# A change to a kernel

A Trainium2 kernel in raw Bass. Each change is traced through the code before it is run; then its result is given, and at the end why.

## The inputs

From the reference program:

~~~python
kernel_name = 'mk_conv_seq_d4_conv_nhwc768_r2_ee526c'
~~~

The reference program's inputs, by name, type and shape:

~~~text
x: float32 [2, 64, 64, 384]
L0_conv_w1: float32 [2, 8, 48, 48]
L0_conv_b1: float32 [2, 8, 48]
L0_conv_w2: float32 [2, 8, 48, 48]
L0_conv_b2: float32 [2, 8, 48]
L1_conv_ln1_g: float32 [384]
L1_conv_ln1_b: float32 [384]
L1_conv_ln2_g: float32 [384]
L1_conv_ln2_b: float32 [384]
L1_conv_w1: float32 [2, 8, 48, 48]
L1_conv_b1: float32 [2, 8, 48]
L1_conv_w2: float32 [2, 8, 48, 48]
L1_conv_b2: float32 [2, 8, 48]
L1_conv_mlp_w1: float32 [384, 1536]
L1_conv_mlp_b1: float32 [1536]
L1_conv_mlp_w2: float32 [1536, 384]
L1_conv_mlp_b2: float32 [384]
L2_conv_w1r: float32 [48, 48]
L2_conv_w1i: float32 [48, 48]
L2_conv_b1: float32 [48, 2]
L2_conv_w2r: float32 [48, 48]
L2_conv_w2i: float32 [48, 48]
L2_conv_b2: float32 [48, 2]
L3_conv_w1: float32 [8, 48, 48, 2]
L3_conv_b1: float32 [8, 48, 2]
L3_conv_w2: float32 [8, 48, 48, 2]
L3_conv_b2: float32 [8, 48, 2]
~~~

## The kernel

This version passes the check below. Parts that the changes do not touch are left out, as marked.

~~~python
from contextlib import ExitStack
import concourse.bass as bass
from concourse import mybir
ALU = mybir.AluOpType
ACT = mybir.ActivationFunctionType
F32 = mybir.dt.float32
F32R = mybir.dt.float32r
P = 128
BATCH, SIDE, CHANNELS = 2, 64, 384
BLOCKS, BLOCK = 8, 48
PAIR = 2 * BLOCK
PAIRS = CHANNELS // PAIR
HALF = SIDE // 2
HIDDEN = 4 * CHANNELS
KC, HC = CHANNELS // P, HIDDEN // P
TOKENS = 4 * P
# ... lines 17 to 25 left out
SPAN = BATCH * HALF
CHAN = 8
CHUNKS = BLOCK // CHAN
ROWCHUNK = 8
ROWCHUNKS = SIDE // ROWCHUNK
# ... lines 31 to 39 stand in the diff
SECOND, BIAS = ROWS, ROWS + PAIR
W_COLS = BIAS + 1
MINUS = W_COLS
# ... lines 43 to 50 stand in the diff
        starts = [sum(sizes[:n]) for n in range(len(sizes))]
        self.groups = list(zip(starts, sizes))
        self.n = len(sizes)
        self.f1_at = [0, 1, 3, 5, 7, 8] if self.full else [0, 1, 3, 4, 6, 7]
        self.f5_at = [2, 3, 4, 5, 6, 7] if self.full else [1, 2, 3, 4, 5, 6]
    def column(self, slot):
# ... lines 57 to 66 stand in the diff
    return LAYER[g // BLOCKS]
def groups_before(g):
    return sum(LAYER[n // BLOCKS].n for n in range(g))
def shrunk_before(g):
    return sum(LAYER[n // BLOCKS].n for n in range(g) if LAYER[n // BLOCKS].shrink)
def buffer_of(unit):
    return unit % 3 if unit < 2 * PAIRS else (unit - 2 * PAIRS) % 3
def uses_before(unit):
    return sum(buffer_of(n) == buffer_of(unit) for n in range(unit))
# ... lines 76 to 82 left out
        body(i, False)
    body(count - 1, True)
def first_of(i):
    return isinstance(i, int) and i == 0
# ... lines 87 to 93 stand in the diff
        def sbr(name, shape):
            return ctx.enter_context(nc.sbuf_tensor(name, shape, F32R))
        def sem(name):
            return ctx.enter_context(nc.semaphore(name))
        after = [nc.dram_tensor(f"after_{n}", (BATCH, SIDE * SIDE, CHANNELS), F32).ap() for n in range(4)]
        layer_in = [x, after[0], after[2], after[3]]
        layer_out = [after[0], after[1], after[3], out]
        const = sb("const", [P, C_COLS])
        lnrow = sb("lnrow", [P, 2, CHANNELS])
        colp = sb("colp", [P, HC + 2 * KC])
# ... lines 104 to 109 stand in the diff
        eps = sb("eps", [P, 1])
        counts = sb("counts", [P, 4])
        w1h = sbr("w1h", [P, KC * HIDDEN])
        xs = [sb("xs0", [P, SIDE, PAIR])]
        with ExitStack() as scope:
            def sb(name, shape, dtype=F32):
                return scope.enter_context(nc.sbuf_tensor(name, shape, dtype))
# ... lines 117 to 123 stand in the diff
            zf = sb("zf", [P, 2, COLS * SIDE])
# ... lines 125 to 131 stand in the diff
                return scope.enter_context(nc.sbuf_tensor(name, shape, dtype))
            om = sb("om", [P, 2, 4, CHANNELS])
            mth = sb("mth", [P, 2, KC, TOKENS], F32R)
            with nc.sbuf_tensor("w1raw", [P, KC * HIDDEN], F32) as w1raw:
                pass
            w1l = sb("w1l", [P, KC * HIDDEN], F32R)
            b2row = sb("b2row", [P, CHANNELS])
# ... lines 139 to 168 stand in the diff
        w1_loaded, w1_low = sem("w1_loaded"), sem("w1_low")
        w2_loaded, w2_high, w2_low = sem("w2_loaded"), sem("w2_high"), sem("w2_low")
        m_loaded = [sem("m_loaded0"), sem("m_loaded1")]
        m_stored = [sem("m_stored0"), sem("m_stored1")]
        st2_done, mv2_ready, rs2_step, rstd2_ready = sem("st2_done"), sem("mv2_ready"), sem("rs2_step"), sem("rstd2_ready")
        xh_ready, skip_ready = sem("xh_ready"), sem("skip_ready")
        turned, mt_ready, mt_high, mt_low = sem("turned"), sem("mt_ready"), sem("mt_high"), sem("mt_low")
        mm1_done, g_ready, g_high, g_low = sem("mm1_done"), sem("g_ready"), sem("g_high"), sem("g_low")
        mm2_done, om_ready = sem("mm2_done"), sem("om_ready")
        def basis(col, width=P):
            return const[:, col:col + width]
        ident = basis(C_ID)
        LOADS = 16 * BATCH * PARTS
# ... lines 182 to 188 left out
        def channels(g, k):
            first = g % 2 * BLOCK + k * CHAN
            return xs[buffer_of(g // 2)][:, :, first:first + CHAN].rearrange("p h c -> p c h")
        def tile_view(a, n):
            return a.rearrange("b (n j p) c -> p (b n) j c", p=P, j=4)[:, bass.ds(n, 1)].rearrange("p o j c -> p (o j) c")
        block = ctx.enter_context(nc.Block())
        @block.sync
# ... lines 196 to 203 stand in the diff
                             ).then_inc(x_loaded[buffer_of(unit)], 16)
            def load_unit(unit):
                for part in range(PARTS):
                    for b in range(BATCH):
                        load_rows(unit, b, part)
            def store_unit(unit):
                for part in range(PARTS):
                    sp.wait_ge(res_ready, ROWCHUNKS * (2 * unit + 1) + PART_ROWS // ROWCHUNK * (part + 1))
                    for b in range(BATCH):
                        sp.dma_start(image(layer_out[unit // PAIRS], b, part * PART_ROWS, PART_ROWS, unit),
                                     xs[buffer_of(unit)][b * SIDE:(b + 1) * SIDE,
                                                         part * PART_ROWS:(part + 1) * PART_ROWS, :]
                                     ).then_inc(stored[buffer_of(unit)], 16)
            def wait_stored(unit):
                sp.wait_ge(stored[buffer_of(unit)], LOADS * (uses_before(unit) + 1))
            def split_loads():
                for m in range(WPARTS):
                    if m:
                        sp.wait_ge(wpart_high, m)
                    sp.dma_start(wraw[:, :], w1[m // 2 * P:(m // 2 + 1) * P, m % 2 * WPART:(m % 2 + 1) * WPART]
# ... lines 224 to 231 stand in the diff
                        sp.dma_start(w2raw[:, :].rearrange("p (k n) -> p k n", k=HC),
                                     w2.rearrange("(k p) n -> p k n", p=P)).then_inc(w2_loaded, 16)
                    store_unit(unit)
                    if unit == 2 * PAIRS - 3:
                        wait_stored(unit)
                        sp.dma_start(w1raw[:, :].rearrange("p (k n) -> p k n", k=KC),
                                     w1.rearrange("(k p) n -> p k n", p=P)).then_inc(w1_loaded, 16)
# ... lines 239 to 245 stand in the diff
                wait_stored(2 * PAIRS - 1)
                for r in range(2):
                    sp.dma_start(xm[:, r], tile_view(after[1], r)).then_inc(m_loaded[r], 16)
                sp.dma_start(b2row[:, :], b2.partition_broadcast(P)).then_inc(s_wts, 16)
                def body(i, last):
                    for r in range(2):
                        if last and r == 1:
                            for n in range(2):
                                sp.wait_ge(m_stored[n], 16 * (TILES // 2 - 1))
# ... lines 255 to 257 left out
                        sp.wait_ge(om_ready, 4 * (r + 1) + i * 8)
                        sp.dma_start(tile_view(after[2], 2 * i + r), om[:, r]).then_inc(m_stored[r], 16)
                        if not last:
                            sp.dma_start(xm[:, r], tile_view(after[1], 2 * i + (2 + r))).then_inc(m_loaded[r], 16)
                iterate(sp, TILES // 2, body)
                for r in range(2):
                    sp.wait_ge(m_stored[r], 16 * TILES // 2)
                load_rows(2 * PAIRS, 1, PARTS - 1)
            sp.dma_start(const[:, 0:C_ID], consts[:, 0:C_ID]).then_inc(s_first, 16)
            for n in range(2):
                sp.dma_start(xs[0][n * SIDE:(n + 1) * SIDE, :, 0:BLOCK], image(x, n, 0, SIDE, 0)[:, :, 0:BLOCK]
# ... lines 269 to 292 stand in the diff
        @block.tensor
        def _(pe):
# ... lines 295 to 302 stand in the diff
                    pe.wait_ge(z_ready, n - 1)
                for c in range(CHAN):
                    for a in range(2):
                        mm = pe.matmul(ps[a * SIDE:(a + 1) * SIDE, F1_BANKS[n % 2], c * SPAN:(c + 1) * SPAN],
                                       xn[:, n % RING, c, :], basis(C_D1 + a * SPAN, SPAN), start=True, stop=True)
                mm.then_inc(f1_done, 1)
            def f2(g, t):
                L = layer_of(g)
                if t == 0:
                    pe.wait_ge(z_ready, CHUNKS * (g + 1))
                    if g == 0:
                        pe.wait_ge(s_const, 16)
                        pe.wait_ge(gap_clear, 1)
                start, size = L.groups[t]
                for n in range(size):
                    slot, col = L.column(start + n)
                    for a in range(2):
                        mm = pe.matmul(ps[a * SIDE:a * SIDE + BLOCK, F2_BANK, n * L.kh:(n + 1) * L.kh],
                                       z[:, g % 2, slot, :], basis(col + a * SIDE, L.kh), start=True, stop=True)
                mm.then_inc(f2_done, 1)
            def m1(g, t):
                L = layer_of(g)
# ... lines 325 to 329 left out
                width = L.groups[t][1] * L.kh
                for rows in (slice(0, SIDE), slice(SIDE, ROWS)):
                    mm = pe.matmul(ps[rows, M1_BANK, 0:width], w[unit % 2][0:MIX, g % 2, rows],
                                   zf[0:MIX, n % 2, 0:width], start=True, stop=True)
                mm.then_inc(m1_done, 1)
            def m2(g, t):
                L = layer_of(g)
                n = groups_before(g) + t
                pe.wait_ge(h_ready, n + 1)
                if n >= 1:
                    pe.wait_ge(u_ready, n)
                mix = w[g // 2 % 2]
                start, size = L.groups[t]
                for c in range(size):
                    for a in range(2):
                        col = SECOND + a * BLOCK if start + c < SPAN else (MINUS, SECOND)[a]
                        mm = pe.matmul(ps[a * L.kh:(a + 1) * L.kh, M2_BANK, c * BLOCK:(c + 1) * BLOCK],
# ... lines 347 to 364 stand in the diff
                mm.then_inc(f5_done, 1)
            def f6(g, k):
                n = ROWCHUNKS * g + k
                if k == 0:
# ... lines 369 to 379 stand in the diff
                for k in range(CHUNKS):
                    f1(first, k)
                for g in range(first, last):
                    L = layer_of(g)
                    for t in range(L.n):
# ... lines 385 to 388 left out
                        done, k = rows_at(g, t)
# ... lines 390 to 401 left out
                m1(g, layer_of(g).n - 1)
                for k in range(1, 4):
                    f6(g - 1, k)
                m2(g, layer_of(g).n - 1)
                f6(g - 1, 4)
# ... lines 407 to 413 stand in the diff
                if k == 0:
                    pe.wait_ge(xh_ready, 4 * (r + 1) + i * 8)
                if k >= 2:
                    pe.wait_ge(mt_ready, KC * r + k - 1 + i * (2 * KC))
                for j in range(4):
                    mm = pe.transpose(ps[:, TURN_BANKS[k % 2], j * P:(j + 1) * P],
                                      xh[:, r, j, k * P:(k + 1) * P], ident)
                mm.then_inc(turned, 1)
            def token_mlp():
                def first(r, i, n):
                    if n == 0:
                        pe.wait_ge(mt_low, KC * (r + 1) + i * (2 * KC))
# ... lines 426 to 429 left out
                    for k in range(KC):
                        at = slice(k * HIDDEN + n * P, k * HIDDEN + (n + 1) * P)
                        for m, (a, b) in enumerate([(w1h, mth), (w1h, mtl), (w1l, mth)]):
                            mm = pe.matmul(ps[:, MM1_BANKS[n % 2], :], a[:, at], b[:, r, k, :],
                                           start=k == 0 and m == 0, stop=k == KC - 1 and m == 2)
                    mm.then_inc(mm1_done, 1)
                def second(r, i, n):
# ... lines 437 to 441 left out
                    at = slice(n * CHANNELS, (n + 1) * CHANNELS)
                    for j in range(4):
                        part = slice(j * P, (j + 1) * P)
                        for m, (a, b) in enumerate([(gh, w2h), (gh, w2l), (gl, w2h)]):
                            mm = pe.matmul(ps[:, MM2_BANKS[j], 0:CHANNELS], a[:, n % 4, part], b[:, at],
# ... lines 447 to 469 left out
        @block.scalar
        def _(act):
            def f1(g, k):
                n = CHUNKS * g + k
                act.wait_ge(f1_done, n + 1)
# ... lines 475 to 495 stand in the diff
                act.wait_ge(m1_done, n + 1)
# ... lines 497 to 520 stand in the diff
                    for t in range(L.n):
                        if t:
                            m1(g, t - 1)
                        elif g > first:
# ... lines 525 to 533 stand in the diff
                        if g == 1 and 1 <= t <= WPARTS:
                            split(t - 1)
# ... lines 536 to 545 stand in the diff
                               bias=colp[:, HC + KC + k:HC + KC + k + 1]).then_inc(mt_ready, 1)
            def token_mlp():
                def first(r, i, n):
                    act.wait_ge(mm1_done, HC * r + n + 1 + i * (2 * HC))
                    wait_past(act, g_low, HC * r + n - 1 + i * (2 * HC))
                    act.activation(g[:, n % 2, :], ps[:, MM1_BANKS[n % 2], :], ACT.Gelu,
                                   bias=colp[:, n:n + 1]).then_inc(g_ready, 1)
                    act.wait_ge(g_ready, HC * r + n + 1 + i * (2 * HC))
                    act.activation(gh[:, n % 4, :], g[:, n % 2, :], ACT.Copy).then_inc(g_high, 1)
# ... lines 555 to 563 left out
                for n in range(HC):
                    at = slice(n * CHANNELS, (n + 1) * CHANNELS)
# ... lines 566 to 574 left out
        def _(dve):
            def m2(g, t):
                L = layer_of(g)
                dve.wait_ge(m2_done, groups_before(g) + t + 1)
                start, size = L.groups[t]
                to = u[0:2 * L.kh, g % 2, :, start:start + size]
                data = ps[0:2 * L.kh, M2_BANK, 0:size * BLOCK]
                turned = data.rearrange("p (s c) -> p c s", c=BLOCK)
                if L.shrink:
                    part = clamp[0:2 * L.kh, 0:size * BLOCK]
                    dve.tensor_scalar(part, data, LAMBDA, -LAMBDA, ALU.min, ALU.max).then_inc(clamped, 1)
# ... lines 586 to 593 stand in the diff
                if L.norm and k == 0:
                    dve.wait_ge(sum_ready, CHUNKS * (g - BLOCKS + 1))
                dve.wait_ge(f6_done, n + 1)
# ... lines 597 to 629 stand in the diff
                    dve.wait_ge(wpart_high, WPARTS)
                low, raw, high = (a[:, :].rearrange("p (k n) -> p k n", k=KC)[:, :, n * P:(n + 1) * P]
                                  for a in (w1l, w1raw, w1h))
# ... lines 633 to 642 stand in the diff
                        done, k = rows_at(g, t)
                        if done >= first and k is not None:
                            f6(done, k)
                        if t:
                            m2(g, t - 1)
# ... lines 648 to 654 stand in the diff
                            split_first(L.n * (g - last + 2) + t - 4)
                g = last - 1
                for k in range(1, 4):
                    f6(g - 1, k)
                m2(g, layer_of(g).n - 1)
# ... lines 660 to 683 left out
            def split_second(n):
                dve.wait_ge(w2_high, n + 1)
                at = slice(n * CHANNELS, (n + 1) * CHANNELS)
# ... lines 687 to 720 left out
            dve.memset(ps[HALF:SIDE, F2_BANK, :], 0.0).then_inc(gap_clear, 1)
# ... lines 722 to 725 left out
            dve.memset(ps[HALF:SIDE, F2_BANK, :], 0.0).then_inc(gap_clear, 1)
            spectral(*SEGMENTS[2])
        @block.gpsimd
        def _(pool):
            pool.memset(power[:, :], -0.5).then_inc(rs_step, 1)
# ... lines 731 to 743 stand in the diff
                real = C_SIGN + (2 if gelu else 1)
                pool.tensor_scalar(row[:, :, SECOND:imag], one[:, :, SECOND:imag], const[0:ROWS, real:real + 1], None,
                                   ALU.mult).then_inc(w_ready, 1)
                if gelu:
                    pool.tensor_scalar(row[:, :, imag:BIAS], one[:, :, imag:BIAS],
                                       const[0:ROWS, C_SIGN + 3:C_SIGN + 4], None, ALU.mult).then_inc(w_ready, 1)
                else:
                    pool.tensor_copy(row[:, :, imag:BIAS], one[:, :, imag:BIAS]).then_inc(w_ready, 1)
                pool.tensor_copy(row[:, :, BIAS:W_COLS], one[:, :, BIAS:W_COLS]).then_inc(w_ready, 1)
                pool.tensor_scalar(row[:, :, MINUS:W_ALL], one[:, :, imag:BIAS], const[0:ROWS, C_SIGN + 4:C_SIGN + 5],
                                   None, ALU.mult).then_inc(w_ready, 1)
            def turn(g, k):
                unit = g // 2
                if k == 0:
                    if g == 0:
                        pool.wait_ge(x_first, 16 * BATCH)
                    elif g % 2 == 0 or unit == 0:
                        pool.wait_ge(x_loaded[buffer_of(unit)], LOADS * (uses_before(unit) + 1))
                n = CHUNKS * g + k
                if n >= RING:
                    pool.wait_ge(f1_done, n - RING + 1)
# ... lines 765 to 786 stand in the diff
                with pool.Fori(0, TILES // 2) as i:
                    root2(0, i)
                    root2(1, i)
            def spectral(first, last):
                for g in range(first, last):
                    for k in range(CHUNKS):
                        if layer_of(g).norm:
# ... lines 794 to 807 stand in the diff
            for k in range(ROWCHUNKS):
# ... lines 809 to 814 stand in the diff
def host_constants():
    import numpy as np
    n, f = np.arange(SIDE), 2 * np.pi / SIDE
    half = np.arange(HALF)
    col = np.stack([np.cos(f * np.outer(n, half)), -np.sin(f * np.outer(n, half))], 1)
    col[:, 1, 0] = (-1.0) ** n
    d1 = np.einsum("wak,bd->bwakd", col, np.eye(BATCH)).reshape(P, 2 * SPAN)
# ... lines 822 to 824 left out
    d6 = np.einsum("akw,bd->akbdw", inv, np.eye(BATCH)).reshape(P, P)
    c, s = np.cos(f * np.outer(n, n)), np.sin(f * np.outer(n, n))
    o = np.zeros((SIDE, SIDE))
    d2 = np.block([[c, -s], [s, c]])
    d2a, d2b = np.block([[c, -s], [o, o]]), np.block([[o, o], [c, -s]])
    d5 = np.block([[c, s], [-s, c]])
    d5h = np.concatenate([d5[0:HALF], d5[SIDE:SIDE + HALF], np.zeros((SIDE, P))], 0)
    sign = np.ones((P, 5))
    sign[SIDE:SIDE + BLOCK, 0] = -1
# ... lines 834 to 840 stand in the diff
    t = np.zeros((BLOCKS, ROWS, W_COLS), np.float32)
    for row in range(2):
        rows = slice(row * SIDE, row * SIDE + BLOCK)
        for to in range(2):
            t[:, rows, to * SIDE:to * SIDE + BLOCK] = w1[row ^ to]
            t[:, rows, SECOND + to * BLOCK:SECOND + (to + 1) * BLOCK] = w2[row ^ to]
# ... lines 847 to 852 stand in the diff
    import concourse.bacc as bacc
    from concourse.bass_utils import run_bass_kernel_spmd
    a = {k: np.asarray(t) for k, t in inputs.items()}
    def all_blocks(t):
        return np.broadcast_to(t, (BLOCKS,) + t.shape)
    spectral = np.stack([
# ... lines 859 to 864 left out
        pack_spectral([a["L3_conv_w1"][..., n] for n in range(2)], [a["L3_conv_b1"][..., n] for n in range(2)],
                      [a["L3_conv_w2"][..., n] for n in range(2)], [a["L3_conv_b2"][..., n] for n in range(2)], 1.0)])
    arrays = {
# ... lines 868 to 873 stand in the diff
        "w1": a["L1_conv_mlp_w1"],
        "w2": a["L1_conv_mlp_w2"],
        "b2": a["L1_conv_mlp_b2"],
# ... lines 877 to 884 left out
~~~

## The check

Each version is built for the chip and then run in the instruction-level simulator with its race detector on. The run must end, and the outputs must be finite and agree with the reference within bounds. A version can fail by a data race, a semaphore race, a deadlock, NaN or inf, wrong values, a read of memory that it has not written, or a refusal by the build. The simulator fills memory that was never written with NaN and refuses most reads of bytes that still belong to an earlier tile. The race detector takes semaphore waits and drains, with what follows from them, as order. Queue order serves between TensorE's matmuls and transposes, except in the row-tile case below; on another engine it does not order a compute instruction's write after an earlier compute instruction's read, whatever the distance. It also counts as data races, when nothing orders them, two engines on one PSUM bank and 32-partition quadrant, reads included; two matmuls from different row tiles of one tiling mode into one bank and quadrant; and two Pool instructions in which different Q7 cores both read or both write the same 16 partitions, the cores being counted from each operand's start partition. A wait on an engine's compute instruction covers its earlier compute instructions. Most reads of SBUF or PSUM bytes last written under another tensor's name are refused, padding included.

## Change 1, to the kernel above

~~~diff
--- before.py
+++ after.py
@@ -31,9 +31,10 @@
 PARTS = 4
 PART_ROWS = SIDE // PARTS
 COLS = 8
-RING = 3
-(C_D1, C_ID, C_D2, C_D2A, C_D2B, C_D5, C_D5H, C_D6A, C_D6B) = [P * n for n in range(9)]
-C_SIGN = 9 * P
+RING = CHUNKS
+STATS = PAIRS + 1
+(C_D1, C_ID, C_D2, C_D2A, C_D2B, C_D5, C_D5H, C_D6) = [P * n for n in range(8)]
+C_SIGN = 8 * P
 C_COLS = C_SIGN + 5
 ROWS = ONE_ROW + 1
 MIX = SIDE + BLOCK
@@ -43,8 +44,8 @@
 W_ALL = W_COLS + BLOCK
 W_STEPS = 6
 class Layer:
-    def __init__(self, index, kh, forward, act, shrink, norm):
-        self.index, self.kh, self.forward = index, kh, forward
+    def __init__(self, index, kh, forward, inverse, act, shrink, norm):
+        self.index, self.kh, self.forward, self.inverse = index, kh, forward, inverse
         self.act, self.shrink, self.norm = act, shrink, norm
         self.full = kh == SIDE
         sizes = [6, 8, 8, 8, 8, 8, 8, 6, 6] if self.full else [8] * 8
@@ -57,10 +58,10 @@
         if slot >= SPAN:
             return slot - SPAN, C_D2B
         return slot, C_D2A if slot < BATCH else C_D2
-LAYER = [Layer(0, SIDE, 1.0, ACT.Relu, True, False),
-         Layer(1, HALF, 1.0 / SIDE, ACT.Gelu, False, True),
-         Layer(2, SIDE, 1.0 / SIDE, ACT.Relu, True, False),
-         Layer(3, SIDE, 1.0 / SIDE, ACT.Relu, True, False)]
+LAYER = [Layer(0, SIDE, 1.0, 1.0 / SIDE, ACT.Relu, True, False),
+         Layer(1, HALF, 1.0 / SIDE, 1.0, ACT.Gelu, False, True),
+         Layer(2, SIDE, 1.0 / SIDE, 1.0, ACT.Relu, True, False),
+         Layer(3, SIDE, 1.0 / SIDE, 1.0, ACT.Relu, True, False)]
 SEGMENTS = [(0, BLOCKS), (BLOCKS, 2 * BLOCKS), (2 * BLOCKS, 4 * BLOCKS)]
 UNITS = LAYERS * PAIRS
 def layer_of(g):
@@ -87,7 +88,7 @@
 def wait_past(engine, semaphore, value):
     if not isinstance(value, int) or value > 0:
         engine.wait_ge(semaphore, value)
-def build(nc, x, consts, spectral, ln1, cols, w1, w2, b2, out):
+def build(nc, x, consts, spectral, lncols, ln1, cols, w1, w2, b2, out):
     with ExitStack() as ctx:
         def sb(name, shape):
             return ctx.enter_context(nc.sbuf_tensor(name, shape, F32))
@@ -104,6 +105,8 @@
         stat = sb("stat", [P, 4, 6])
         mv = sb("mv", [P, SIDE, 2])
         rstd = sb("rstd", [P, SIDE])
+        shift = sb("shift", [P, SIDE])
+        lncol = sb("lncol", [P, 2, BLOCKS])
         mv2 = sb("mv2", [P, 2, 4, 2])
         rstd2 = sb("rstd2", [P, 2, 4])
         power = sb("power", [P, 1])
@@ -117,7 +120,7 @@
             xs.extend([sb("xs1", [P, SIDE, PAIR]), sb("xs2", [P, SIDE, PAIR])])
             with nc.sbuf_tensor("wraw", [P, WPART], F32) as wraw:
                 pass
-            st = sb("st", [P, SIDE, PAIRS, 6])
+            st = sb("st", [P, SIDE, STATS, 6])
             xn = sb("xn", [P, RING, CHAN, SIDE])
             z = sb("z", [P, 2, SPAN, BLOCK])
             u = sb("u", [P, 2, BLOCK, SPAN + BATCH])
@@ -125,7 +128,7 @@
             h = sb("h", [P, 2, COLS * SIDE])
             clamp = sb("clamp", [P, COLS * BLOCK])
             v = sb("v", [P, 2, SIDE, BLOCK])
-            wstage = sb("wstage", [P, 2, W_COLS])
+            wstage = sb("wstage", [P, 2, 2, W_COLS])
             w = [sb(f"w{n}", [P, 2, W_ALL]) for n in range(2)]
         with ExitStack() as scope:
             def sb(name, shape, dtype=F32):
@@ -139,30 +142,33 @@
             g = sb("g", [P, 2, TOKENS])
             sb("rest", [P, SIDE * PAIR - KC * HIDDEN - CHANNELS - 2 * TOKENS])
             xm = sb("xm", [P, 2, 4, CHANNELS])
+            mt = sb("mt", [P, KC, TOKENS])
+            sb("rest2", [P, SIDE * STATS * 6 + RING * CHAN * SIDE - 2 * 4 * CHANNELS - KC * TOKENS])
             with nc.sbuf_tensor("w2raw", [P, KC * HIDDEN], F32) as w2raw:
                 pass
             w2l = sb("w2l", [P, KC * HIDDEN], F32R)
             w2h = sb("w2h", [P, KC * HIDDEN], F32R)
             gl = sb("gl", [P, 4, TOKENS], F32R)
             xh = sb("xh", [P, 2, 4, CHANNELS])
-            mt = sb("mt", [P, KC, TOKENS])
             mtl = sb("mtl", [P, 2, KC, TOKENS], F32R)
             gh = sb("gh", [P, 4, TOKENS], F32R)
         ps = ctx.enter_context(nc.psum_tensor("ps", [P, 8, 512], F32))
         F1_BANKS, F6_BANKS = (0, 1), (6, 7)
         F2_BANK, M1_BANK, M2_BANK, F5_BANK = 2, 3, 4, 5
+        LAST_BANKS = (F5_BANK, M1_BANK)
         TURN_BANKS, MM1_BANKS, MM2_BANKS = (6, 7), (4, 5), (0, 1, 2, 3)
         s_first, s_const, s_wts = sem("s_first"), sem("s_const"), sem("s_wts")
         x_loaded = [sem(f"x_loaded{n}") for n in range(3)]
         stored = [sem(f"stored{n}") for n in range(3)]
         x_first = sem("x_first")
-        w_loaded, w_ready = sem("w_loaded"), sem("w_ready")
+        w_loaded, w_ready = [sem("w_loaded0"), sem("w_loaded1")], sem("w_ready")
         f1_done, f2_done, m1_done, m2_done = sem("f1_done"), sem("f2_done"), sem("m1_done"), sem("m2_done")
         f5_done, f6_done = sem("f5_done"), sem("f6_done")
         z_ready, zf_ready, h_ready = sem("z_ready"), sem("zf_ready"), sem("h_ready")
         clamped, u_ready, v_ready = sem("clamped"), sem("u_ready"), sem("v_ready")
         res_ready, gap_clear, u_clear = sem("res_ready"), sem("gap_clear"), sem("u_clear")
-        centred, scaled, xn_ready, sum_ready = sem("centred"), sem("scaled"), sem("xn_ready"), sem("sum_ready")
+        centred, xn_ready, rows_ready, sum_ready = sem("centred"), sem("xn_ready"), sem("rows_ready"), sem("sum_ready")
+        gained, zf_part, u_part, col_ready = sem("gained"), sem("zf_part"), sem("u_part"), sem("col_ready")
         xt_ready = sem("xt_ready")
         st_done, mv_ready, rs_step, rstd_ready = sem("st_done"), sem("mv_ready"), sem("rs_step"), sem("rstd_ready")
         wpart_loaded, wpart_high = sem("wpart_loaded"), sem("wpart_high")
@@ -196,8 +202,11 @@
         def _(sp):
             def load_weights(unit):
                 layer, i = unit // PAIRS, unit % PAIRS
-                sp.dma_start(wstage[0:ROWS, :, :],
-                             spectral[layer].rearrange("(g k) p n -> p g k n", k=2)[:, i]).then_inc(w_loaded, 16)
+                if unit >= 2:
+                    sp.wait_ge(w_ready, W_STEPS * (unit - 1))
+                sp.dma_start(wstage[0:ROWS, unit % 2, :, :],
+                             spectral[layer].rearrange("(g k) p n -> p g k n", k=2)[:, i]
+                             ).then_inc(w_loaded[unit % 2], 16)
             def load_rows(unit, b, part):
                 sp.dma_start(xs[buffer_of(unit)][b * SIDE:(b + 1) * SIDE, part * PART_ROWS:(part + 1) * PART_ROWS, :],
                              image(layer_in[unit // PAIRS], b, part * PART_ROWS, PART_ROWS, unit)
@@ -224,8 +233,7 @@
                                  ).then_inc(wpart_loaded, 16)
             def units(first, last):
                 for unit in range(first, last):
-                    if unit + 2 < last:
-                        sp.wait_ge(w_ready, W_STEPS * (unit + 2))
+                    if unit + 2 < UNITS:
                         load_weights(unit + 2)
                     if unit == 2 * PAIRS - 1:
                         sp.wait_ge(f2_done, groups_before(2 * BLOCKS))
@@ -239,7 +247,7 @@
                     elif unit + 3 < last:
                         wait_stored(unit)
                         if unit < PAIRS:
-                            sp.wait_ge(st_done, SIDE * (unit + 1))
+                            sp.wait_ge(st_done, SIDE * (unit + 1 if unit < PAIRS - 1 else STATS))
                         load_unit(unit + 3)
             def token_mlp_moves():
                 wait_stored(2 * PAIRS - 2)
@@ -269,24 +277,21 @@
                              ).then_inc(x_first, 16)
             sp.dma_start(const[:, C_ID:], consts[:, C_ID:]).then_inc(s_const, 16)
             load_weights(0)
+            load_weights(1)
             for n in range(2):
                 sp.dma_start(xs[0][n * SIDE:(n + 1) * SIDE, :, BLOCK:PAIR], image(x, n, 0, SIDE, 0)[:, :, BLOCK:PAIR]
                              ).then_inc(x_loaded[0], 16 * PARTS)
             load_unit(1)
-            sp.wait_ge(w_ready, W_STEPS)
-            load_weights(1)
             load_unit(2)
             sp.dma_start(lnrow[:, :, :], ln1.rearrange("a c -> (a c)").partition_broadcast(P)
                          .rearrange("p (a c) -> p a c", a=2)).then_inc(s_wts, 16)
+            sp.dma_start(lncol[:, :, :], lncols).then_inc(s_wts, 16)
             sp.dma_start(colp[:, :], cols).then_inc(s_wts, 16)
             split_loads()
             units(0, 2 * PAIRS)
             token_mlp_moves()
-            load_weights(2 * PAIRS)
             load_unit(2 * PAIRS + 1)
             load_unit(2 * PAIRS + 2)
-            sp.wait_ge(w_ready, W_STEPS * (2 * PAIRS + 1))
-            load_weights(2 * PAIRS + 1)
             units(2 * PAIRS, 4 * PAIRS)
             for unit in range(4 * PAIRS - 3, 4 * PAIRS):
                 wait_stored(unit)
@@ -295,8 +300,10 @@
             def f1(g, k):
                 L = layer_of(g)
                 n = CHUNKS * g + k
-                if L.norm:
-                    pe.wait_ge(xn_ready, n - CHUNKS * BLOCKS + 1)
+                if L.norm and g == BLOCKS:
+                    pe.wait_ge(rows_ready, SIDE)
+                elif L.norm:
+                    pe.wait_ge(xn_ready, n - CHUNKS * (BLOCKS + 1) + 1)
                 else:
                     pe.wait_ge(xt_ready, n + 1 - (CHUNKS * BLOCKS if L.index > 1 else 0))
                 if n >= 2:
@@ -347,18 +354,18 @@
                                        h[0:ROWS, n % 2, c * L.kh:(c + 1) * L.kh],
                                        mix[0:ROWS, g % 2, col:col + BLOCK], start=True, stop=True)
                 mm.then_inc(m2_done, 1)
-            def f5(g, k):
+            def f5(g, k, bank=F5_BANK, reuse=1):
                 L = layer_of(g)
                 n = CHUNKS * g + k
                 if k == 0:
                     pe.wait_ge(u_ready, groups_before(g + 1))
                     if L.norm and g % BLOCKS < 2:
                         pe.wait_ge(u_clear, 2)
-                if n >= 1:
-                    pe.wait_ge(v_ready, n)
+                if n >= reuse:
+                    pe.wait_ge(v_ready, n + 1 - reuse)
                 for c in range(CHAN):
                     for a in range(2):
-                        mm = pe.matmul(ps[a * SIDE:(a + 1) * SIDE, F5_BANK, c * SIDE:(c + 1) * SIDE],
+                        mm = pe.matmul(ps[a * SIDE:(a + 1) * SIDE, bank, c * SIDE:(c + 1) * SIDE],
                                        u[0:2 * L.kh, g % 2, k * CHAN + c, BATCH * a:BATCH * a + SPAN],
                                        const[0:2 * L.kh, (C_D5 if L.full else C_D5H) + a * SIDE:][:, 0:SIDE],
                                        start=True, stop=True)
@@ -369,11 +376,10 @@
                     pe.wait_ge(v_ready, CHUNKS * (g + 1))
                 if n >= 2:
                     pe.wait_ge(res_ready, n - 1)
-                col = C_D6A if g < BLOCKS else C_D6B
                 rows = slice(k * ROWCHUNK, (k + 1) * ROWCHUNK)
                 for a in range(2):
                     mm = pe.matmul(ps[a * SIDE:(a + 1) * SIDE, F6_BANKS[n % 2], 0:ROWCHUNK * BLOCK],
-                                   basis(col + a * SIDE, SIDE), v[:, g % 2, rows, :].rearrange("p h c -> p (h c)"),
+                                   basis(C_D6 + a * SIDE, SIDE), v[:, g % 2, rows, :].rearrange("p h c -> p (h c)"),
                                    start=True, stop=True)
                 mm.then_inc(f6_done, 1)
             def spectral(first, last):
@@ -407,7 +413,7 @@
                 for k in range(CHUNKS):
                     if k < 3:
                         f6(g - 1, 5 + k)
-                    f5(g, k)
+                    f5(g, k, LAST_BANKS[k % 2], 2)
                 for k in range(ROWCHUNKS):
                     f6(g, k)
             def turn(r, i, k):
@@ -475,21 +481,37 @@
                 act.activation(z[:, g % 2, :, k * CHAN:(k + 1) * CHAN],
                                ps[:, F1_BANKS[n % 2], :].rearrange("p (c s) -> p s c", s=SPAN),
                                ACT.Copy, scale=layer_of(g).forward).then_inc(z_ready, 1)
-            def gain(n):
-                if n == 0:
-                    act.wait_ge(s_wts, 32)
-                act.wait_ge(scaled, n + 1)
-                for c in range(CHAN):
-                    data, channel = xn[:, n % RING, c, :], n * CHAN + c
-                    ins = act.activation(data, data, ACT.Identity, scale=lnrow[:, 0, channel:channel + 1],
-                                         bias=lnrow[:, 1, channel:channel + 1])
-                ins.then_inc(xn_ready, 1)
+            def normalise_row(r):
+                if r == 0:
+                    act.wait_ge(f1_done, CHUNKS * BLOCKS)
+                    act.wait_ge(x_loaded[buffer_of(PAIRS)], LOADS * (uses_before(PAIRS) + 1))
+                if r % ROWCHUNK == 0:
+                    act.wait_ge(rstd_ready, r // ROWCHUNK + 1)
+                act.activation(xn[:, :, :, r], xs[buffer_of(PAIRS)][:, r, 0:BLOCK].rearrange("p (k c) -> p k c", c=CHAN),
+                               ACT.Identity, scale=rstd[:, r:r + 1], bias=shift[:, r:r + 1]).then_inc(rows_ready, 1)
             def f2(g, t):
                 L = layer_of(g)
                 n = groups_before(g) + t
                 act.wait_ge(f2_done, n + 1)
                 width = L.groups[t][1] * L.kh
-                act.activation(zf[0:MIX, n % 2, 0:width], ps[0:MIX, F2_BANK, 0:width], ACT.Copy).then_inc(zf_ready, 1)
+                to, data = zf[0:MIX, n % 2, 0:width], ps[0:MIX, F2_BANK, 0:width]
+                if not L.norm:
+                    act.activation(to, data, ACT.Copy).then_inc(zf_ready, 1)
+                    return
+                block = g - BLOCKS
+                if g == BLOCKS and t == 0:
+                    act.wait_ge(s_wts, 48)
+                    act.wait_ge(col_ready, 1)
+                done = act.activation(to, data, ACT.Identity, scale=lncol[0:MIX, 0, block:block + 1])
+                if t:
+                    done.then_inc(zf_ready, 1)
+                else:
+                    done.then_inc(zf_part, 1)
+                    act.wait_ge(zf_part, block + 1)
+                    step = slice(0, BATCH * L.kh, L.kh)
+                    act.activation(zf[0:BLOCK, n % 2, step], ps[0:BLOCK, F2_BANK, step], ACT.Identity,
+                                   scale=lncol[0:BLOCK, 0, block:block + 1],
+                                   bias=lncol[0:BLOCK, 1, block:block + 1]).then_inc(zf_ready, 1)
             def m1(g, t):
                 L = layer_of(g)
                 n = groups_before(g) + t
@@ -497,24 +519,21 @@
                 width = L.groups[t][1] * L.kh
                 act.activation(h[0:ROWS, n % 2, 0:width], ps[0:ROWS, M1_BANK, 0:width],
                                L.act, bias=w[g // 2 % 2][0:ROWS, g % 2, BIAS:W_COLS]).then_inc(h_ready, 1)
-            def f5(g, k):
+            def f5(g, k, bank=F5_BANK):
                 act.wait_ge(f5_done, CHUNKS * g + k + 1)
                 if k == 0 and g >= 2:
                     act.wait_ge(f6_done, ROWCHUNKS * (g - 1))
                 act.activation(v[:, g % 2, :, k * CHAN:(k + 1) * CHAN],
-                               ps[:, F5_BANK, :].rearrange("p (c h) -> p h c", h=SIDE), ACT.Copy).then_inc(v_ready, 1)
+                               ps[:, bank, :].rearrange("p (c h) -> p h c", h=SIDE), ACT.Copy,
+                               scale=layer_of(g).inverse).then_inc(v_ready, 1)
             def split(m):
                 act.wait_ge(wpart_loaded, 16 * (m + 1))
                 act.activation(w1h[:, m * WPART:(m + 1) * WPART], wraw[:, :], ACT.Copy).then_inc(wpart_high, 1)
             def spectral(first, last):
-                norm = LAYER[first // BLOCKS].norm
-                ahead = 1
-                if norm:
-                    for n in range(ahead):
-                        gain(n)
+                if LAYER[first // BLOCKS].norm:
+                    for r in range(SIDE):
+                        normalise_row(r)
                 for k in range(CHUNKS):
-                    if norm:
-                        gain(k + ahead)
                     f1(first, k)
                 for g in range(first, last):
                     L = layer_of(g)
@@ -525,9 +544,6 @@
                             m1(g - 1, layer_of(g - 1).n - 1)
                         f2(g, t)
                         if t in L.f1_at and g + 1 < last:
-                            n = CHUNKS * (g + 1 - first) + L.f1_at.index(t) + ahead
-                            if norm and n < CHUNKS * (last - first):
-                                gain(n)
                             f1(g + 1, L.f1_at.index(t))
                         if t in L.f5_at and g > first:
                             f5(g - 1, L.f5_at.index(t))
@@ -536,10 +552,10 @@
                 g = last - 1
                 m1(g, layer_of(g).n - 1)
                 for k in range(CHUNKS):
-                    f5(g, k)
+                    f5(g, k, LAST_BANKS[k % 2])
             def turn(r, i, k):
                 if r == 0 and k == 0 and first_of(i):
-                    act.wait_ge(s_wts, 32)
+                    act.wait_ge(s_wts, 48)
                 act.wait_ge(turned, KC * r + k + 1 + i * (2 * KC))
                 act.activation(mt[:, k, :], ps[:, TURN_BANKS[k % 2], :], ACT.Identity,
                                scale=colp[:, HC + k:HC + k + 1],
@@ -586,8 +602,17 @@
                     dve.wait_ge(clamped, shrunk_before(g) + t + 1)
                     dve.tensor_tensor(to, turned, part.rearrange("p (s c) -> p c s", c=BLOCK),
                                       ALU.subtract).then_inc(u_ready, 1)
+                elif t:
+                    dve.tensor_copy(to, turned).then_inc(u_ready, 1)
                 else:
-                    dve.tensor_copy(to, turned).then_inc(u_ready, 1)
+                    block = g - BLOCKS
+                    if block == 0:
+                        dve.wait_ge(s_wts, 48)
+                    dve.tensor_copy(to, turned).then_inc(u_part, 1)
+                    dve.wait_ge(u_part, block + 1)
+                    mean = u[0:1, g % 2, :, 0:BATCH]
+                    offset = lnrow[0:1, 1, block * BLOCK:(block + 1) * BLOCK].unsqueeze(2).to_broadcast([1, BLOCK, BATCH])
+                    dve.scalar_tensor_tensor(mean, offset, float(SIDE), mean, ALU.mult, ALU.add).then_inc(u_ready, 1)
             def f6(g, k):
                 n = ROWCHUNKS * g + k
                 L = layer_of(g)
@@ -597,33 +622,36 @@
                 to = residual(g, k * ROWCHUNK, ROWCHUNK)
                 dve.tensor_tensor(to, ps[:, F6_BANKS[n % 2], 0:ROWCHUNK * BLOCK].rearrange("p (h c) -> p h c", c=BLOCK),
                                   to, ALU.add).then_inc(res_ready, 1)
-                if L.index == 0 and g % 2:
+                last = g >= BLOCKS - 2
+                if L.index == 0 and (g % 2 or last):
                     dve.wait_ge(res_ready, n + 1)
                     if g == 1 and k == 0:
                         dve.wait_ge(wpart_high, WPARTS)
                     for r in range(k * ROWCHUNK, (k + 1) * ROWCHUNK):
-                        dve.bn_stats(st[:, r, g // 2, :], xs[buffer_of(g // 2)][:, r, :]).then_inc(st_done, 1)
+                        data = xs[buffer_of(g // 2)][:, r, :]
+                        if last:
+                            data = data[:, g % 2 * BLOCK:(g % 2 + 1) * BLOCK]
+                        dve.bn_stats(st[:, r, g - PAIRS + 1 if last else g // 2, :], data).then_inc(st_done, 1)
                     if g == BLOCKS - 1:
-                        dve.wait_ge(st_done, (PAIRS - 1) * SIDE + (k + 1) * ROWCHUNK)
+                        dve.wait_ge(st_done, (STATS - 1) * SIDE + (k + 1) * ROWCHUNK)
                         for r in range(k * ROWCHUNK, (k + 1) * ROWCHUNK):
                             dve.bn_aggr(mv[:, r, :], st[:, r].rearrange("p a b -> p (a b)")).then_inc(mv_ready, 1)
             def centre(n):
                 g, k = BLOCKS + n // CHUNKS, n % CHUNKS
                 unit = g // 2
-                if n == 0:
+                if n == CHUNKS:
                     dve.wait_ge(mv_ready, SIDE)
                     dve.wait_ge(rstd_ready, ROWCHUNKS)
-                    dve.wait_ge(f1_done, CHUNKS * BLOCKS)
+                    dve.wait_ge(x_loaded[buffer_of(unit)], LOADS * (uses_before(unit) + 1))
                 if k == 0 and g % 2 == 0:
                     dve.wait_ge(x_loaded[buffer_of(unit)], LOADS * (uses_before(unit) + 1))
-                if n >= RING:
-                    dve.wait_ge(sum_ready, n - RING + 1)
+                dve.wait_ge(sum_ready, n - RING + 1)
                 to = xn[:, n % RING]
                 mean = mv[:, :, 0].unsqueeze(1).to_broadcast([P, CHAN, SIDE])
                 dve.tensor_tensor(to, channels(g, k), mean, ALU.subtract).then_inc(centred, 1)
-                dve.wait_ge(centred, n + 1)
+                dve.wait_ge(centred, n - CHUNKS + 1)
                 dve.tensor_tensor(to, to, rstd[:, :].unsqueeze(1).to_broadcast([P, CHAN, SIDE]),
-                                  ALU.mult).then_inc(scaled, 1)
+                                  ALU.mult).then_inc(xn_ready, 1)
             def split_first(n):
                 if n == 0:
                     dve.wait_ge(w1_loaded, 16)
@@ -633,10 +661,8 @@
                 dve.tensor_tensor(low, raw, high, ALU.subtract).then_inc(w1_low, 1)
             def spectral(first, last):
                 norm = LAYER[first // BLOCKS].norm
-                ahead = 2
                 if norm:
-                    for n in range(CHUNKS + ahead):
-                        centre(n)
+                    centre(CHUNKS)
                 for g in range(first, last):
                     L = layer_of(g)
                     for t in range(L.n):
@@ -648,7 +674,7 @@
                         elif g > first:
                             m2(g - 1, layer_of(g - 1).n - 1)
                         if norm and t in L.f1_at:
-                            n = CHUNKS * (g + 1 - first) + L.f1_at.index(t) + ahead
+                            n = CHUNKS * (g + 1 - first) + L.f1_at.index(t) + 1
                             if n < CHUNKS * (last - first):
                                 centre(n)
                         if norm and 0 <= L.n * (g - last + 2) + t - 4 < HC:
@@ -731,13 +757,13 @@
             pool.memset(eps[:, :], LN_EPS).then_inc(rs_step, 1)
             def weights(unit):
                 gelu = LAYER[unit // PAIRS].act == ACT.Gelu
-                pool.wait_ge(w_loaded, 16 * (unit + 1))
+                pool.wait_ge(w_loaded[unit % 2], 16 * (unit // 2 + 1))
                 if unit >= 2:
                     pool.wait_ge(m2_done, groups_before(2 * unit - 2))
                 n = unit % 2
                 imag = SECOND + BLOCK
-                src, to = wstage[0:MIX], w[n][0:MIX]
-                one, row = wstage[0:ROWS], w[n][0:ROWS]
+                src, to = wstage[0:MIX, n], w[n][0:MIX]
+                one, row = wstage[0:ROWS, n], w[n][0:ROWS]
                 minus = const[0:MIX, C_SIGN:C_SIGN + 1].unsqueeze(1).to_broadcast([MIX, 2, SIDE])
                 pool.tensor_tensor(to[:, :, 0:SIDE], src[:, :, 0:SIDE], minus, ALU.mult).then_inc(w_ready, 1)
                 pool.tensor_copy(to[:, :, SIDE:ROWS], src[:, :, SIDE:ROWS]).then_inc(w_ready, 1)
@@ -765,22 +791,28 @@
                 pool.tensor_copy(xn[:, n % RING], channels(g, k)).then_inc(xt_ready, 1)
             def keep(n):
                 g, k = BLOCKS + n // CHUNKS, n % CHUNKS
-                data = channels(g, k)
+                data, channel = channels(g, k), n * CHAN
                 pool.wait_ge(f1_done, CHUNKS * BLOCKS + n + 1)
+                scale = lnrow[:, 0, channel:channel + CHAN].unsqueeze(2).to_broadcast([P, CHAN, SIDE])
+                pool.tensor_tensor(xn[:, n % RING], xn[:, n % RING], scale, ALU.mult).then_inc(gained, 1)
+                pool.wait_ge(gained, n + 1)
                 pool.tensor_tensor(data, data, xn[:, n % RING], ALU.add).then_inc(sum_ready, 1)
             def root(k):
                 at = slice(k * ROWCHUNK, (k + 1) * ROWCHUNK)
                 pool.wait_ge(mv_ready, (k + 1) * ROWCHUNK)
                 pool.tensor_tensor(rstd[:, at], mv[:, at, 1], eps[:, :].to_broadcast([P, ROWCHUNK]), ALU.add).then_inc(rs_step, 1)
-                pool.wait_ge(rs_step, 3 + k)
-                pool.tensor_tensor(rstd[:, at], rstd[:, at], power[:, :].to_broadcast([P, ROWCHUNK]), ALU.pow).then_inc(rstd_ready, 1)
+                pool.tensor_scalar(shift[:, at], mv[:, at, 0], -1.0, None, ALU.mult).then_inc(rs_step, 1)
+                pool.wait_ge(rs_step, 4 + 3 * k)
+                pool.tensor_tensor(rstd[:, at], rstd[:, at], power[:, :].to_broadcast([P, ROWCHUNK]), ALU.pow).then_inc(rs_step, 1)
+                pool.wait_ge(rs_step, 5 + 3 * k)
+                pool.tensor_tensor(shift[:, at], shift[:, at], rstd[:, at], ALU.mult).then_inc(rstd_ready, 1)
             def token_mlp():
                 def root2(r, i):
                     pool.wait_ge(mv2_ready, 4 * (r + 1) + i * 8)
                     pool.tensor_tensor(rstd2[:, r, :], mv2[:, r, :, 1], eps[:, :].to_broadcast([P, 4]), ALU.add).then_inc(rs2_step, 1)
                     pool.wait_ge(rs2_step, r + 1 + i * 2)
                     pool.tensor_tensor(rstd2[:, r, :], rstd2[:, r, :], power[:, :].to_broadcast([P, 4]), ALU.pow).then_inc(rstd2_ready, 1)
-                    pool.wait_ge(s_wts, 48)
+                    pool.wait_ge(s_wts, 64)
                     pool.wait_ge(xh_ready, 4 * (r + 1) + i * 8)
                     pool.tensor_tensor(xm[:, r], xm[:, r], b2row[:, :].unsqueeze(1).to_broadcast([P, 4, CHANNELS]),
                                        ALU.add).then_inc(skip_ready, 1)
@@ -794,14 +826,15 @@
                             keep(CHUNKS * (g - first) + k)
                         else:
                             turn(g, k)
-                        if k == RING - 1 and g % 2 and g > first + 1 and g + 1 not in (2 * BLOCKS, 4 * BLOCKS):
+                        if k == 2 and g % 2 and g > first + 1 and g + 1 < 4 * BLOCKS:
                             weights((g + 1) // 2)
-                        if k == CHUNKS - 1 and g in (0, 2 * BLOCKS):
-                            if g == 0:
-                                pool.wait_ge(s_const, 16)
-                            weights(g // 2)
-                            weights(g // 2 + 1)
+                    if g == 0:
+                        pool.wait_ge(s_const, 16)
+                        weights(0)
+                        weights(1)
             spectral(*SEGMENTS[0])
+            pool.wait_ge(s_wts, 48)
+            pool.tensor_scalar(lncol[:, 1, :], lncol[:, 1, :], float(SIDE), None, ALU.mult).then_inc(col_ready, 1)
             pool.wait_ge(f5_done, CHUNKS * BLOCKS)
             for n in range(2):
                 pool.memset(u[0:SIDE, n, :, SPAN:], 0.0).then_inc(u_clear, 1)
@@ -809,6 +842,7 @@
                 root(k)
             weights(PAIRS + 1)
             spectral(*SEGMENTS[1])
+            weights(2 * PAIRS + 1)
             token_mlp()
             pool.wait_ge(om_ready, 4 * TILES)
             spectral(*SEGMENTS[2])
@@ -834,7 +868,7 @@
     sign[SIDE:SIDE + BLOCK, 1:3] = -1
     sign[ONE_ROW, 2:4] = 1 / ONE_GELU
     sign[:, 4] = -1
-    return np.concatenate([d1, np.eye(P), d2, d2a, d2b, d5, d5h, d6 / (SIDE * SIDE), d6 / SIDE, sign],
+    return np.concatenate([d1, np.eye(P), d2, d2a, d2b, d5, d5h, d6 / SIDE, sign],
                           1).astype(np.float32)
 def pack_spectral(w1, b1, w2, b2, one):
     import numpy as np
@@ -847,6 +881,13 @@
         t[:, ONE_ROW, SECOND + row * BLOCK:SECOND + (row + 1) * BLOCK] = b2[row]
         t[:, rows, BIAS] = b1[row]
     t[:, ONE_ROW, BIAS] = one
+    return t
+def ln_columns(g, b):
+    import numpy as np
+    t = np.zeros((P, 2, BLOCKS), np.float32)
+    for row in range(2):
+        t[row * SIDE:row * SIDE + BLOCK, 0] = g.reshape(BLOCKS, BLOCK).T
+    t[0:BLOCK, 1] = b.reshape(BLOCKS, BLOCK).T
     return t
 def kernel(**inputs):
     import numpy as np
@@ -868,6 +909,7 @@
         "x": a["x"].reshape(BATCH, SIDE * SIDE, CHANNELS),
         "consts": host_constants(),
         "spectral": spectral,
+        "lncols": ln_columns(a["L1_conv_ln1_g"], a["L1_conv_ln1_b"]),
         "ln1": np.stack([a["L1_conv_ln1_g"], a["L1_conv_ln1_b"]]),
         "cols": np.concatenate([a["L1_conv_mlp_b1"].reshape(HC, P), a["L1_conv_ln2_g"].reshape(KC, P),
                                 a["L1_conv_ln2_b"].reshape(KC, P)]).T,
~~~

### Trace

1. Hunks in order.
- RING becomes CHUNKS = 6; STATS = PAIRS+1 = 5; one D6 constant block is dropped.
- Layer gains `inverse`.
- `shift`, `lncol` are added; `st` grows to 5 slots, `wstage` to two halves; `mt` moves and `rest2` pads.
- LAST_BANKS = (5, 3); semaphores `w_loaded[2]`, `rows_ready`, `gained`, `zf_part`, `u_part`, `col_ready`.
- sp: weight prefetch, `st_done` wait, `lncol` load on `s_wts`.
- pe: f1 wait, f5 bank and reuse, f6 constant.
- act: `normalise_row`, f2 scale and bias, f5 bank and scale.
- dve: m2 mean term, bn_stats by halves, `centre` from n = 6.
- pool: `weights`, `keep`, `root`, `lncol` scaling.
- host: constants, `ln_columns`.

2. Algebra. Layer 0 formerly used d6/(64·64); now v is scaled by 1/64 and d6 is divided by 64: equal. Layers 1 to 3 use d6/SIDE with inverse 1. For layer 1, forward is 1/64. Gain commutes with the per-channel FFT, so `lncol[:,0]` scales f2's output rows (channels at 0..47 and 64..111). The bias adds a DC term: sum over 64·64 of b times 1/64 = 64b. `lncol[:,1]` is scaled by `float(SIDE)`: matches. It goes to rows 0..47 (real) at step 0, L.kh, slots 0 and 1 (BATCH DC columns), first frequency: `slice(0, BATCH*kh, kh)` = 0, 32. Correct, provided slot order is s = k·BATCH + b. d1 is `"wak,bd->bwakd"`, so k then d: slots 0, 1 are k = 0. Correct.

3. Why does m2 add `offset*SIDE` to the mean? The block's output contains a residual of the normalised input. `keep` now computes data + xn·gain, omitting ln bias b. Adding b everywhere means a DC term at u. The inverse is d6/SIDE times d5 unscaled: d5 at DC gives 1 for each h, then d6 DC gives 1/64 if `inv` is 1 at k = 0. So u[DC] needs 64b: `float(SIDE)`. Row 0 of u is real, kh row 0; slots 0 and 1. Matches. `lnrow[0:1,1,...]` unsqueezed gives [1,48,2]; `mean` is [1,48,2]. Both SBUF inputs start at partition 0. Legal.

4. `scale=lncol[0:MIX,...]`: MIX = 112. Rows 48..63 are zero in `lncol`; PSUM rows there times 0 are finite because `gap_clear` or earlier matmuls wrote them. For kh = 32, data at f2 rows 0..47 and 64..111, and 48..63 are cleared by the DVE memset of partitions 32..63 whole bank. Finite.

5. Sequencing of the DC fix: `done.then_inc(zf_part)`, `wait_ge(zf_part, block+1)`, then the overwrite increments `zf_ready`. A strict write-after-write with a wait. m1 on pe waits `zf_ready`, one increment per group: still one. F2_BANK reuse: before the next f2, pe issues `m1`, which waits `zf_ready`, incremented at the second read. Good. `u_ready` likewise counts one per t; M2_BANK is read only by the copy, and `u_ready` is later.

6. `u` read-modify-write by DVE: `u_part` is waited block+1 before. Later t's tensor_copy write other slots. f5 waits all `u_ready`. For g%2 reuse, m2 at t = 0 of g+2 writes u after f5 of g; are the waits the same as before? `dve.wait_ge(m2_done...)`, where pe's m2 follows f5 in queue; a wait on a pe instruction covers earlier ones. Holds as before.

7. `s_wts`: loads are lnrow, lncol, colp = 48, then b2row 64. Waits: act 48, dve 48, pool 48 and 64. b2row is issued in token_mlp_moves, so 64 is all four; 48 can be met only by the first three unless b2row could land early. b2row issues after `wait_stored(2*PAIRS-1)`, which depends on all of layer 1, whose act wait for 48 came first. The act token wait for 48 in `turn` comes later, but 48 has been reached. No ambiguity.

8. `lncol` scaling by Pool: `tensor_scalar` in place after 48; act waits `s_wts` 48 and `col_ready` 1. Only read there. The 1 for [:,0] is untouched. Fine.

9. `w_loaded[2]`: unit's load increments index unit%2; pool waits 16·(unit//2+1). Two loads of one parity in flight? load_weights(unit) waits `w_ready >= 6*(unit-1)`, i.e. weights(unit-2) done, which consumed the prior load. W_STEPS = 6: count steps in `weights`: tensor_tensor, copy, tensor_scalar, imag, BIAS copy, MINUS = 6. Good.

10. Order of pool's weights: segment 0: after g = 0, weights 0, 1. The condition `k==2 and g%2 and g>first+1 and g+1<32`: g = 3, 5, 7 → units 2, 3, 4. Then weights(PAIRS+1 = 5). Segment 1: g = 11 → 6, 13 → 7, 15 → 8; then weights(9). Segment 2: g = 19 → 10, ... 29 → 15. Each unit once, in order. sp's load(unit+2) at iteration unit: waits 6·(unit+1), i.e. weights(unit) done: unit = 0 needs weights 0. Units 0..7 load 2..9; `unit+2 < UNITS`=16 then loads to 15. Good.

11. Deadlock check at weights(4), g = 7 of segment 0: waits `m2_done >= groups_before(6)`; load 4 was issued by sp at iteration 2 once weights(2) completed. Pool stalled at g = 7 k = 2 until m2 of g = 5 completes, while pe has xt for g = 7 k = 0, 1 and needs k = 2 onward during g = 6's loop. m2(5, last) is issued at the start of g = 6's loop. Fine. Loads: sp reaches iteration 2 after store_unit(1) and its load of unit 4 (= next layer? `unit+3 < last` is 8, so yes). unit 1's load 4 waits st_done 64·2 and wait_stored(1). Unit 4 reads after[0], unit 0 stored. Fine. weights(8) at g = 15: load 8 at sp iteration 6, needs weights(6). sp at iteration 6 follows iteration 5's store(5), i.e. g = 11 residuals. Pool g = 15 waits load 8, and sp gets there without pool g = 15. At iteration 6's `unit==2*PAIRS-3`=5 `wait_stored` is earlier. weights(9) waits load 9 in iteration 7: `load_weights(unit+2)` precedes the f2 wait. Good; needs weights(7), done.

12. wstage lifetime: weights(8), (9) write `w` during the MLP? `w` and `wstage` lie at the end of the spectral scope, possibly over the MLP scope. w[0], w[1] were formerly loaded after the MLP (`load_weights(2*PAIRS)` removed; `weights(g//2)` at g = 2·BLOCKS removed). Now they must survive the MLP. Do the MLP tiles reach `wstage` and `w`?

13. Sizes after xs0, in floats per partition. Spectral: xs1, xs2 6144 each = 12288; then st 64·5·6 = 1920; xn 6·8·64 = 3072; z 2·64·48 = 6144 (SPAN = 64); u 2·48·66 = 6336; zf 1024; h 1024; clamp 384; v 6144; then wstage. Offset of wstage = 12288+1920+3072+6144+6336+1024+1024+384+6144 = 38336, if the omitted line holds only h's neighbour already printed.

14. MLP: om 3072; mth 2·3·512 = 3072 (running 6144); w1l 4608 (10752); b2row 384; g 1024; rest 6144−4608−384−1024 = 128 → 12288; xm 3072; mt 1536; rest2 = 1920+3072−3072−1536 = 384 → 12288+4992 = 17280; w2l 4608 (21888); w2h 4608 (26496); gl 2048 (28544); xh 3072 (31616); mtl 3072 (34688); gh 2048 (36736). 36736 < 38336, so `wstage` and `w` survive.

15. Does w2l at 17280, loaded through w2raw, overlay z as before? w2raw at 17280..21888 covers z (17280..23424). sp waits f2_done of all before it. Formerly also z-aligned. xm and mt overlay st and xn: xm loads after wait_stored(7), after keep finished. mt written by act late. w2h spans z and u, in an order held by left-out waits; w2h's write follows `w2_loaded` and offsets 21888..26496 reach u (23424..29760). u is last read by f5 of g = 15, and the split order is in unprinted lines, but the layout from z on keeps its relative positions except mt's removal, which shifts mtl and gh by 1536 to earlier places: 31616 lies in v (32192) and clamp (31808). These are written after mt_ready, late. Total space: xs0 6144, w1h 4608, const 1029, lnrow 768, colp 18, small stat 24, mv 128, rstd 64, shift 64, lncol 16, counts, eps; w = 2·2·W_ALL. ROWS about 113 (ONE_ROW = 112): BIAS 209, W_COLS 210, W_ALL 258 → w 1032, wstage 840. Sum 38336+840+1032+6144+4608+1029+768+18+24+128+64+64+16+16+8+6 ≈ 53101 floats = 212404 bytes; the limit is about 212,800. The padding to alignment is not stated, so it fits closely, about 400 bytes spare before padding.

16. Stats by halves: st slots g//2 = 0, 1, 2 for units 0..2, then g = 6 → 3, g = 7 → 4. st_done total 5·64; sp's unit 3 branch `unit < PAIRS-1 else STATS` waits 320. Wait (STATS−1)·64+(k+1)·8 is right. But bn_aggr gets unequal counts, 96·3 and 48·2. bn_stats records counts per even and odd halves, 6 values, so aggregation by count is right if weighted; the Trainium skill does not say.

17. normalise_row: act waits f1_done 48, x_loaded of unit 4, rstd_ready. rstd_ready counts per root; rs_step: 2 memsets, then three per root: root 0 after its add and shift = 4, pow = 5, matching `4+3k`, `5+3k`. WAR on xn: turn's writes are covered by f1_done 48. `rows_ready` 64 gates f1 of g = 8. centre(6) waits sum_ready 1 before rewriting slot 0; sum comes after f1_done. keep(0) reads xn after f1, whose rows_ready is transitive. xn for the next is pe-gated by xn_ready n−53+... = n − 54 + 1 with n = 54: 1. Good.

18. centre's pacing: at n = 7 in g = 8, t = f1_at[0]: needs sum_ready 2; pool's keep gives it after f1_done 50. pe issues f1(8, 0..5) up front. Later centre(12) needs sum_ready 7, following f1(9, 0), reached in g = 8's loop. DVE looks one ahead; pe f1(9,5) at t = 7 uses centre(11). centre(12) occurs at t = 7 in DVE, waiting on f1(9,0). No cycle. `centre` unit 4 odd half reads unit 4 data untouched by keep of the even half.

19. Last-group banks: f5(g,k) alternates 5 and 3 with reuse 2. k = 0 uses bank 5 waiting v_ready n−1, but f5(g−1,5) used bank 5 at n−1, needing v_ready n. `v_ready n−1` covers only n−2. However f6(g−1, 0) waits `v_ready, CHUNKS*g` = n and precedes on pe. Closed by the k = 0 condition in f6. Bank 3, k = 1: m1 last consumed by act's h read; m2(g,last) on pe waited h_ready. Closed. Next segment f5 begins well later at reuse 1: waits v_ready n. First m1 of the next segment after k = 5 in bank 3: f6(g,0) waits all v_ready. Closed.

20. PSUM reads and `lncol` operand partitions are legal; f6 for kept data waits sum_ready 6·(g−7), in place. keep's `scale` is a Pool broadcast over all 128 partitions, lnrow loaded by pool's wait 48. Pool weights in `w` read by act's bias and pe through w_ready waits in left-out lines.

21. Forecast: passes. The riskiest new access is bank 5 by f5 with reuse 2, closed by f6's `v_ready` wait; the residual doubts are bn_aggr's counts and the tight space.

Verdict before the run: it passes the check (chance of passing: 73 in 100).

### Result

The version passed the check. It also gave the right result on a Trainium2 chip.

## Why change 1 passed

A near version failed with a data race:

~~~text
RaceCondition: Single-core race (core 0)
WRITE(w2raw) without proper synchronization with prior op READ(xn) which is Pool instruction #228, but this WRITE is only synchronized with Pool instructions through #222. The current op is SDMA packets on HWDGE queue of SP (qSPDynamicHW) engines 0,1,2,3,4,5,6,7,8,9,10,11,12,13,14,15 (#138 on engine 0).
Prior Instruction I-25308 :  PL TensorTensor wait:S[gained]>=45 out=[dt.float32@xs1_set+64:[[6144, 128], [1, 8], [96, 64]]] in=[dt.float32@xs1_set+64:[[6144, 128], [1, 8], [96, 64]], dt.float32@xn_set+1024:[[3072, 128], [1, 512]]] op=AluOpType.add  update:S[sum_ready]++1
[cut]
~~~

From that version to this one:

~~~diff
--- before.py
+++ after.py
@@ -143,4 +143,6 @@
             sb("rest", [P, SIDE * PAIR - KC * HIDDEN - CHANNELS - 2 * TOKENS])
             xm = sb("xm", [P, 2, 4, CHANNELS])
+            mt = sb("mt", [P, KC, TOKENS])
+            sb("rest2", [P, SIDE * STATS * 6 + RING * CHAN * SIDE - 2 * 4 * CHANNELS - KC * TOKENS])
             with nc.sbuf_tensor("w2raw", [P, KC * HIDDEN], F32) as w2raw:
                 pass
@@ -149,5 +151,4 @@
             gl = sb("gl", [P, 4, TOKENS], F32R)
             xh = sb("xh", [P, 2, 4, CHANNELS])
-            mt = sb("mt", [P, KC, TOKENS])
             mtl = sb("mtl", [P, 2, KC, TOKENS], F32R)
             gh = sb("gh", [P, 4, TOKENS], F32R)
~~~

The near version broke at `w2raw`. Just before that load `sp` adds only a wait on `f2_done`, `groups_before(2 * BLOCKS)`. That covers f2's reads of `z`, but not Pool's last reads of `xn` in `keep`.

Offsets in floats per partition from the start of `xs1`: `st` begins at 12288, `xn` at 14208, and `z` spans 17280 to 23424.

`xm` and `mt` end at 16896. `rest2` adds 1920 + 3072 − 3072 − 1536 = 384, so `w2raw` spans 17280 to 21888, inside `z`.

The near version has neither `rest2` nor the early `mt`, so `w2raw` starts at 15360, inside `xn`. Its message shows this. The Pool add with `wait:S[gained]>=45` is `keep(44)`, reading `xn_set+1024`, floats 15232 to 15744. The DMA was synchronized only through Pool #222, and the read is #228.

The parent needed no pad: its `st` and `xn`, 1536 each, equal `xm`'s 3072, so `w2raw` began at `z`.

What now lies over `xn` is written later: `xm` loads after `wait_stored(2 * PAIRS - 1)`, which follows every `keep`, and `mt` is filled from transposes of that data. The deciding rule comes from the code and the message: the wait must cover every reader of the overlaid bytes.

The trace in hindsight. The forecast was right. Steps 14 and 15 decided it: `w2raw` at 17280 covers only `z`, which the `f2_done` wait guards.

Step 11, "has xt for g = 7 k = 0, 1 and needs k = 2 onward": false. `turn(g, k)` precedes `weights` in the `k == 2` trip, so k = 0 to 2 are issued and 3 onward is missing. The deadlock conclusion stands.

Step 15, "31616 lies in v (32192) and clamp (31808)": false. 31616 lies in `h`, 30784 to 31808; `mtl` runs on into `clamp` and `v`.

Step 15's space sum guesses `ROWS` and counts no padding. Step 19's "precedes on pe" rests on left-out lines that issue `f6(g-1, 0)`.

Step 21 named bank 5 as riskiest; the near version broke at `w2raw`. The result settles the space and `bn_aggr` doubts.

To carry over. When buffers in one of two overlaid scopes change size, recompute the offset of each tile in the other scope and check that the wait before its first write covers every reader of the bytes it now overlays, including a later reader on another engine.
